# A change to a kernel

A Trainium2 kernel in Tile. Each change is traced through the code before it is run; then its result is given, and at the end why.

## The inputs

From the reference program:

~~~python
kernel_name = 'mk_flamingo_gated_d2_seqx_r4_b9f3e1'
~~~

The reference program's inputs, by name, type and shape:

~~~text
x: float32 [32, 112, 256]
ctx_512: float32 [32, 375, 128]
g_xattn: float32 [2]
g_ffn: float32 [2]
L0_xattn_Wq: float32 [256, 256]
L0_xattn_bq: float32 [256]
L0_xattn_Wk: float32 [128, 256]
L0_xattn_bk: float32 [256]
L0_xattn_Wv: float32 [128, 256]
L0_xattn_bv: float32 [256]
L0_xattn_Wo: float32 [256, 256]
L0_xattn_bo: float32 [256]
L0_ffn_wf: float32 [256, 256]
L0_ffn_uf: float32 [256, 256]
L0_ffn_bf: float32 [256]
L0_ffn_wi: float32 [256, 256]
L0_ffn_ui: float32 [256, 256]
L0_ffn_bi: float32 [256]
L0_ffn_wc: float32 [256, 256]
L0_ffn_uc: float32 [256, 256]
L0_ffn_bc: float32 [256]
L0_ffn_wo: float32 [256, 256]
L0_ffn_uo: float32 [256, 256]
L0_ffn_bo: float32 [256]
L0_ffn_in_c: float32 [256]
L1_xattn_Wq: float32 [256, 1024]
L1_xattn_Wk: float32 [128, 1024]
L1_xattn_Wv: float32 [128, 1024]
L1_xattn_Wo: float32 [1024, 256]
L1_xattn_bo: float32 [256]
L1_ffn_centroids: float32 [64, 256]
L1_ffn_expert_biases: float32 [64]
L1_ffn_Ws_up: float32 [256, 128]
L1_ffn_Ws_down: float32 [128, 256]
L1_ffn_W_up: float32 [64, 256, 128]
L1_ffn_W_down: float32 [64, 128, 256]
~~~

## The kernel

This version passes the check below. Parts that the changes do not touch are left out, as marked.

~~~python
from contextlib import ExitStack
import concourse.bass as bass
import concourse.tile as tile
from concourse import mybir
# ... lines 5 to 10 stand in the diff
PSUM = bass.MemoryType.PSUM
DRAM = bass.MemoryType.DRAM
B, S, D = 32, 112, 256
LKV, DC = 375, 128
NH = 16
KC, NKC = 125, 3
G = 4
NG = B // G
# ... lines 19 to 26 stand in the diff
R_BO0, R_BOF, R_BO1, R_EB, R_G = 0, 256, 512, 768, 832
NROW = 836
@with_exitstack
def flamingo_kernel(ctx: ExitStack, tc: tile.TileContext, a: dict, out: bass.AP):
    nc = tc.nc
    const = ctx.enter_context(tc.tile_pool(name="const", bufs=1))
    ident = const.tile([128, 128], F32, tag="ident", name="ident")
    make_identity(nc, ident)
    eps = const.tile([S, 1], F32, tag="eps", name="eps")
    nc.gpsimd.memset(eps, EPS)
    cols = const.tile([128, 14], F32, tag="cols", name="cols")
    nc.sync.dma_start(cols, a["cols"])
    rows = const.tile([S, NROW], F32, tag="rows", name="rows")
    nc.sync.dma_start(rows, a["rows"].partition_broadcast(S))
# ... lines 41 to 49 stand in the diff
        nc.vector.bn_aggr(stats[:, b, :], st)
    def inverse_std(tag):
        sd = small.tile([S, B], F32, tag="sd", name=f"sd_{tag}", bufs=1)
        nc.scalar.activation(sd, stats[:, :, 1], AF.Sqrt, bias=eps)
# ... lines 54 to 61 stand in the diff
                xn[:, j, :], xs[g][:, j, :], stats[:, b, 0:1], rstd[:, b : b + 1],
# ... lines 63 to 69 stand in the diff
                )
            nc.vector.tensor_copy(dst[:, c, :], pt)
    def add_gated(b, branch, gate):
        xb = xs[b // G][:, b % G, :]
        nc.vector.scalar_tensor_tensor(xb, branch, tg[:, gate : gate + 1], xb, ALU.mult, ALU.add)
        row_stats(b)
    def softmax_group(pools, tag, score):
        p = pools["p"].tile([S, G, LKV], F32, tag="p", name=f"p_{tag}")
        nmax = small.tile([S, 4], F32, tag="nmax", name=f"nmax_{tag}")
        tot = small.tile([S, 4], F32, tag="tot", name=f"tot_{tag}")
        for h in range(2):
            ps = pools["ps_s"].tile([S, 2, 512], F32, tag="s", name=f"ps_{tag}_{h}")
            for i in range(2):
                score(2 * h + i, ps[:, i, :LKV])
            nc.vector.tensor_reduce(
                nmax[:, 2 * h : 2 * h + 2], ps[:, :, :LKV], AX.X, ALU.max, negate=True
            )
            for i in range(2):
                j = 2 * h + i
                nc.scalar.activation(
                    p[:, j, :], ps[:, i, :LKV], AF.Exp,
                    bias=nmax[:, j : j + 1], accum_out=tot[:, j : j + 1],
                )
        inv = small.tile([S, 4], F32, tag="inv", name=f"inv_{tag}")
        nc.vector.reciprocal(inv, tot)
        for j in range(4):
            nc.vector.tensor_scalar(p[:, j, :], p[:, j, :], inv[:, j : j + 1], None, ALU.mult)
        return p
    def transposed_group(pools, tag, p, n):
        pT = pools["p"].tile([KC, NKC, 4 * S], F32, tag="pT", name=f"pT_{tag}")
        for kc in range(NKC):
            pt = pools["ps_t"].tile([KC, 4 * S], F32, tag="t", name=f"pt_{tag}_{kc}")
            for j in range(4):
                nc.tensor.transpose(
                    pt[:, j * S : (j + 1) * S], p[:, j, kc * KC : (kc + 1) * KC], ident[:S, :S]
                )
            if (n + kc) % 2:
                nc.scalar.copy(pT[:, kc, :], pt)
            else:
                nc.vector.tensor_copy(pT[:, kc, :], pt)
        return pT
    def output_rows(pools, tag, b, oT, w, nchunk, bias, gate):
        po = pools["ps_m"].tile([S, D], F32, tag="mm", name=f"po_{tag}_{b}")
        for c in range(nchunk):
            nc.tensor.matmul(
                po, oT[:, c, :], w[:, c, :], start=(c == 0), stop=(c == nchunk - 1)
            )
        t = work.tile([S, D], F32, tag="t", name=f"to_{tag}_{b}")
        nc.vector.tensor_tensor(t, po, rows[:, bias : bias + D], ALU.add)
        add_gated(b, t, gate)
    def run_attention(first, second):
        held = None
        for b in range(B):
            for g in range(4):
                p = first(b, g)
                if held is not None:
# ... lines 126 to 131 stand in the diff
        with ExitStack() as ph:
            wp = ph.enter_context(tc.tile_pool(name="w0", bufs=1))
            wq = wp.tile([128, 2, D], F32, tag="wq", name="wq0")
            wk = wp.tile([DC, D], F32, tag="wk", name="wk0")
            wv = wp.tile([DC, 2 * D], F32, tag="wv", name="wv0")
            wo = wp.tile([128, 2, D], F32, tag="wo", name="wo0")
            for g in range(NG):
                nc.sync.dma_start(
                    xs[g], a["x"][g * G : (g + 1) * G].rearrange("b s d -> s b d")
                )
                if g == 0:
                    nc.sync.dma_start(wq, a["wq0"].rearrange("(c p) m -> p c m", p=128))
                    nc.sync.dma_start(wk, a["wk0"])
                    nc.sync.dma_start(cts[0], a["ctxT"][:, 0:G, :])
                    nc.sync.dma_start(wv, a["wv0"])
                    nc.sync.dma_start(wo, a["wo0"].rearrange("(c p) m -> p c m", p=128))
            for g in range(1, NG):
                nc.sync.dma_start(cts[g], a["ctxT"][:, g * G : (g + 1) * G, :])
            par = wp.tile([128, 2], F32, tag="par", name="par")
            nc.vector.tensor_reduce(
                par, ident.rearrange("p (a r j) -> p r a j", r=2, j=16), AX.XY, ALU.add
            )
            nc.vector.tensor_scalar(par, par, 0.25, None, ALU.mult)
            pools = {
                "p": ph.enter_context(tc.tile_pool(name="p0", bufs=2)),
                "kv": ph.enter_context(tc.tile_pool(name="kv0", bufs=2)),
                "ps_s": ph.enter_context(tc.tile_pool(name="ps_s0", bufs=2, space=PSUM)),
                "ps_t": ph.enter_context(tc.tile_pool(name="ps_t0", bufs=2, space=PSUM)),
                "ps_m": ph.enter_context(tc.tile_pool(name="ps_m0", bufs=2, space=PSUM)),
            }
            kvp, ps_m = pools["kv"], pools["ps_m"]
            for b in range(B):
                row_stats(b)
            rstd = inverse_std("a0")
            live = {}
            def queries0(g):
                xT = kvp.tile([128, 2, GT], F32, tag="xT", name=f"xTa_{g}", bufs=1)
                normed_T(g, rstd, xT, ps_m, "a0")
                qm = kvp.tile([128, 2, 2, GT], F32, tag="qm", name=f"qm_{g}")
                for c in range(2):
                    pq = ps_m.tile([128, GT], F32, tag="mm", name=f"pq0_{g}_{c}")
                    for k in range(2):
                        nc.tensor.matmul(
                            pq, wq[:, k, c * 128 : (c + 1) * 128], xT[:, k, :],
                            start=(k == 0), stop=(k == 1),
                        )
                    for r in range(2):
                        nc.vector.tensor_scalar(
                            qm[:, c, r, :], pq, cols[:, C_BQ + c : C_BQ + c + 1],
                            par[:, r : r + 1], ALU.add, ALU.mult,
                        )
                live["q"] = qm
            def keys0(b):
                ct = cts[b // G][:, b % G, :]
                kT = kvp.tile([128, 2, LKV], F32, tag="kT", name=f"kT0_{b}")
                for c in range(2):
                    pk = ps_m.tile([128, LKV], F32, tag="mm", name=f"pk0_{b}_{c}")
# ... lines 189 to 194 left out
                v = kvp.tile([KC, NKC, 2 * D], F32, tag="v", name=f"v0_{b}")
                for kc in range(NKC):
                    pv = ps_m.tile([KC, 2 * D], F32, tag="mm", name=f"pv0_{b}_{kc}")
                    nc.tensor.matmul(
                        pv, ct[:, kc * KC : (kc + 1) * KC], wv, start=True, stop=True
                    )
                    nc.scalar.copy(v[:, kc, :], pv)
                oT = kvp.tile([128, 2, S], F32, tag="oT", name=f"oT0_{b}")
                live[b] = (kT, v, oT)
            def first0(b, g):
                if g == 0:
                    if b % G == 0:
                        queries0(b // G)
                    keys0(b)
                kT, qm, j0 = live[b][0], live["q"], (b % G) * S
                def score(j, dst):
                    h = 4 * g + j
                    c, r0 = h // 8, 32 * (h // 2 % 4)
                    nc.tensor.matmul(
                        dst, qm[r0 : r0 + 32, c, h % 2, j0 : j0 + S], kT[r0 : r0 + 32, c, :],
                        start=True, stop=True,
                    )
                return softmax_group(pools, f"a0_{b}_{g}", score)
            def second0(b, g, p):
                _, v, oT = live[b]
                pT = transposed_group(pools, f"a0_{b}_{g}", p, g)
                po = ps_m.tile([128, S], F32, tag="mm", name=f"pav0_{b}_{g}")
                c, base = g // 2, 64 * (g % 2)
                for i in range(2):
                    dst = po[base + 32 * i : base + 32 * i + 32, :]
                    for r in range(2):
                        j = 2 * i + r
                        h = 4 * g + j
                        for kc in range(NKC):
                            nc.tensor.matmul(
                                dst, v[:, kc, 32 * h : 32 * h + 32],
# ... lines 231 to 233 left out
                nc.vector.tensor_scalar(
                    oT[base : base + 64, c, :], po[base : base + 64, :],
                    cols[base : base + 64, C_BV + c : C_BV + c + 1], None, ALU.add,
                )
                if g == 3:
                    output_rows(pools, "a0", b, oT, wo, 2, R_BO0, 0)
                    del live[b]
            run_attention(first0, second0)
        with ExitStack() as ph:
            wp = ph.enter_context(tc.tile_pool(name="wr", bufs=1))
            wg = wp.tile([128, 2, 3 * D], F32, tag="wg", name="wg")
            ug = wp.tile([128, 2, 3 * D], F32, tag="ug", name="ug")
            wot = wp.tile([128, 2, D], F32, tag="wot", name="wot")
            uot = wp.tile([128, 2, D], F32, tag="uot", name="uot")
            for dst, name in ((wg, "wg"), (ug, "ug"), (wot, "wot"), (uot, "uot")):
                nc.sync.dma_start(dst, a[name].rearrange("(c p) m -> p c m", p=128))
            rp = ph.enter_context(tc.tile_pool(name="r", bufs=2))
            ps_g = ph.enter_context(tc.tile_pool(name="ps_g", bufs=2, space=PSUM))
            ps_m = ph.enter_context(tc.tile_pool(name="ps_mr", bufs=2, space=PSUM))
            rstd = inverse_std("r")
            xTs = []
            def norm_r(g):
                xT = wp.tile([128, 2, GT], F32, tag=f"xT{g}", name=f"xTr_{g}")
                normed_T(g, rstd, xT, ps_m, "r")
                xTs.append(xT)
            def from_x(t):
                ps = []
                for q in range(3):
                    pg = ps_g.tile([128, 2, S], F32, tag=f"g{q}", name=f"pg{q}_{t}")
                    for m in range(2):
                        for k in range(2):
                            nc.tensor.matmul(
                                pg[:, m, :], wg[:, k, q * D + m * 128 : q * D + m * 128 + 128],
                                xTs[t // G][:, k, (t % G) * S : (t % G + 1) * S],
                                start=(m == 0 and k == 0), stop=False, skip_group_check=True,
                            )
                    ps.append(pg)
                return ps
            cT = rp.tile([128, 2, S], F32, tag="c", name="c_init")
            nc.vector.tensor_copy(
                cT, cols[:, C_INC : C_INC + 2].unsqueeze(2).to_broadcast([128, 2, S])
# ... lines 275 to 277 left out
            for t in range(B):
                if t % G == 0 and t // G + 1 < NG:
                    norm_r(t // G + 1)
                gates = []
                for q in range(3):
                    for m in range(2):
                        for k in range(2):
                            nc.tensor.matmul(
                                ps[q][:, m, :],
                                ug[:, k, q * D + m * 128 : q * D + m * 128 + 128], cT[:, k, :],
                                start=False, stop=(m == 1 and k == 1), skip_group_check=True,
                            )
                    gt = rp.tile([128, 2, S], F32, tag=f"gate{q}", name=f"gate{q}_{t}")
                    for m in range(2):
                        nc.scalar.activation(
                            gt[:, m, :], ps[q][:, m, :], AF.Tanh if q == 0 else AF.Sigmoid,
                            bias=cols[:, C_BG + 2 * q + m : C_BG + 2 * q + m + 1],
                        )
                    gates.append(gt)
                if t + 1 < B:
                    ps = from_x(t + 1)
                tanh_g, sig_i, sig_f = gates
                nc.vector.tensor_tensor(tanh_g, tanh_g, sig_i, ALU.mult)
                nc.vector.tensor_tensor(sig_f, sig_f, cT, ALU.mult)
                cT = rp.tile([128, 2, S], F32, tag="c", name=f"c_{t}")
                nc.vector.tensor_tensor(cT, tanh_g, sig_f, ALU.add)
            pc = ps_m.tile([S, D], F32, tag="mm", name="pc")
            for k in range(2):
                nc.tensor.matmul(pc, cT[:, k, :], uot[:, k, :], start=(k == 0), stop=(k == 1))
            cterm = rp.tile([S, D], F32, tag="cterm", name="cterm", bufs=1)
            nc.vector.tensor_tensor(cterm, pc, rows[:, R_BOF : R_BOF + D], ALU.add)
            for t in range(B):
                po = ps_m.tile([S, D], F32, tag="mm", name=f"ph_{t}")
                for k in range(2):
                    nc.tensor.matmul(
                        po, xTs[t // G][:, k, (t % G) * S : (t % G + 1) * S], wot[:, k, :],
                        start=(k == 0), stop=(k == 1),
                    )
                h = work.tile([S, D], F32, tag="t", name=f"h_{t}")
                nc.vector.tensor_tensor(h, po, cterm, ALU.add)
                nc.scalar.activation(h, h, AF.Tanh)
                add_gated(t, h, 2)
        with ExitStack() as ph:
            wp = ph.enter_context(tc.tile_pool(name="w1", bufs=1))
            wq = wp.tile([128, 2, INNER], F32, tag="wq", name="wq1")
            wk = wp.tile([DC, INNER], F32, tag="wk", name="wk1")
            wv = wp.tile([DC, INNER], F32, tag="wv", name="wv1")
            wo = wp.tile([128, 8, D], F32, tag="wo", name="wo1")
            nc.sync.dma_start(wq, a["wq1"].rearrange("(c p) m -> p c m", p=128))
            nc.sync.dma_start(wk, a["wk1"])
            nc.sync.dma_start(wv, a["wv1"])
            nc.sync.dma_start(wo, a["wo1"].rearrange("(c p) m -> p c m", p=128))
            pools = {
                "p": ph.enter_context(tc.tile_pool(name="p1", bufs=2)),
                "kv": ph.enter_context(tc.tile_pool(name="kv1", bufs=2)),
                "ps_s": ph.enter_context(tc.tile_pool(name="ps_s1", bufs=2, space=PSUM)),
                "ps_t": ph.enter_context(tc.tile_pool(name="ps_t1", bufs=2, space=PSUM)),
# ... lines 335 to 340 stand in the diff
                if b % G == 0:
                    xT = kvp.tile([128, 2, GT], F32, tag="xT", name=f"xTb_{b}")
                    normed_T(b // G, rstd, xT, ps_m, "a1")
                    live["x"] = xT
                xT, t0 = live["x"], (b % G) * S
                qT = kvp.tile([128, 8, 2 * S], F32, tag="qT", name=f"qT1_{b}")
                for c in range(8):
                    pq = ps_m.tile([128, 2 * S], F32, tag="mm", name=f"pq1_{b}_{c}")
                    for k in range(2):
                        nc.tensor.matmul(
                            pq, wq[:, k, c * 128 : (c + 1) * 128], xT[:, k, t0 : t0 + 2 * S],
                            start=(k == 0), stop=(k == 1),
                        )
                    nc.vector.tensor_scalar(qT[:, c, :], pq, 0.125, None, ALU.mult)
                live["q"] = qT
            def first1(b, g):
                if g == 0:
                    if b % 2 == 0:
                        queries1(b)
                    live[b] = kvp.tile([128, 8, S], F32, tag="oT", name=f"oT1_{b}")
                ct = cts[b // G][:, b % G, :]
                kT = kvp.tile([128, 2, LKV], F32, tag="kT", name=f"kT1_{b}_{g}")
                for i in range(2):
                    c = 2 * g + i
                    pk = ps_m.tile([128, LKV], F32, tag="mm", name=f"pk1_{b}_{c}")
                    nc.tensor.matmul(
                        pk, wk[:, c * 128 : (c + 1) * 128], ct, start=True, stop=True
                    )
                    nc.scalar.copy(kT[:, i, :], pk)
                v = kvp.tile([KC, NKC, 256], F32, tag="v", name=f"v1_{b}_{g}")
                for kc in range(NKC):
                    pv = ps_m.tile([KC, 256], F32, tag="mm", name=f"pv1_{b}_{g}_{kc}")
                    nc.tensor.matmul(
                        pv, ct[:, kc * KC : (kc + 1) * KC], wv[:, g * 256 : (g + 1) * 256],
                        start=True, stop=True,
                    )
                    if kc == 1:
                        nc.vector.tensor_copy(v[:, kc, :], pv)
                    else:
                        nc.scalar.copy(v[:, kc, :], pv)
                qT, j0 = live["q"], (b % 2) * S
                def score(j, dst):
                    i, r0 = j // 2, 64 * (j % 2)
                    nc.tensor.matmul(
                        dst, qT[r0 : r0 + 64, 2 * g + i, j0 : j0 + S], kT[r0 : r0 + 64, i, :],
                        start=True, stop=True,
                    )
                return v, softmax_group(pools, f"a1_{b}_{g}", score)
            def second1(b, g, vp):
                v, p = vp
                pT = transposed_group(pools, f"a1_{b}_{g}", p, g)
                oT = live[b]
                po = ps_m.tile([128, 2, S], F32, tag="mm", name=f"pav1_{b}_{g}")
                for j in range(4):
                    r0 = 64 * (j % 2)
                    for kc in range(NKC):
                        nc.tensor.matmul(
                            po[r0 : r0 + 64, j // 2, :], v[:, kc, 64 * j : 64 * j + 64],
                            pT[:, kc, j * S : (j + 1) * S],
                            start=(kc == 0), stop=(kc == NKC - 1),
                        )
                nc.vector.tensor_copy(oT[:, 2 * g : 2 * g + 2, :], po)
# ... lines 403 to 523 stand in the diff
    from concourse.bass_utils import run_bass_kernel_spmd as run
    i = {k: np.asarray(v) for k, v in inputs.items()}
    def col(*names):
        return [i[n].reshape(2, 128).T for n in names]
    wv = i["L0_xattn_Wv"].reshape(DC, NH // 2, 2, 16)
    wv0 = np.zeros((DC, NH // 2, 2, 2, 16), np.float32)
    wv0[:, :, 0, 0] = wv[:, :, 0]
    wv0[:, :, 1, 1] = wv[:, :, 1]
    arrays = {
        "x": i["x"],
        "ctxT": i["ctx_512"].transpose(2, 0, 1),
        "cols": np.concatenate(
            col("L0_xattn_bq", "L0_xattn_bk", "L0_xattn_bv", "L0_ffn_in_c",
                "L0_ffn_bc", "L0_ffn_bi", "L0_ffn_bf"), 1),
        "rows": np.concatenate(
            [i[n] for n in ("L0_xattn_bo", "L0_ffn_bo", "L1_xattn_bo",
                            "L1_ffn_expert_biases", "g_xattn", "g_ffn")]),
        "wq0": i["L0_xattn_Wq"],
        "wk0": i["L0_xattn_Wk"],
        "wv0": wv0.reshape(DC, 2 * D),
        "wo0": i["L0_xattn_Wo"],
        "wg": np.concatenate([i["L0_ffn_wc"].T, i["L0_ffn_wi"].T, i["L0_ffn_wf"].T], 1),
        "ug": np.concatenate([i["L0_ffn_uc"].T, i["L0_ffn_ui"].T, i["L0_ffn_uf"].T], 1),
        "wot": i["L0_ffn_wo"].T,
        "uot": i["L0_ffn_uo"].T,
        "wq1": i["L1_xattn_Wq"],
        "wk1": i["L1_xattn_Wk"],
        "wv1": i["L1_xattn_Wv"],
        "wo1": i["L1_xattn_Wo"],
        "centT": i["L1_ffn_centroids"].T,
        "ws_up": i["L1_ffn_Ws_up"],
        "ws_down": i["L1_ffn_Ws_down"],
        "w_up": i["L1_ffn_W_up"].reshape(E, 2, 128, F).transpose(2, 0, 1, 3),
        "w_down": i["L1_ffn_W_down"].transpose(1, 0, 2),
    }
    arrays = {f"in_{k}": np.ascontiguousarray(v) for k, v in arrays.items()}
    nc = bacc.Bacc("TRN2", target_bir_lowering=False, num_devices=1)
    aps = {
        k[3:]: nc.dram_tensor(k, v.shape, mybir.dt.from_np(v.dtype), kind="ExternalInput").ap()
        for k, v in arrays.items()
    }
    out = nc.dram_tensor("out", (B, S, D), F32, kind="ExternalOutput").ap()
    with tile.TileContext(nc) as tc:
        flamingo_kernel(tc, aps, out)
    return run(nc, [arrays], core_ids=[0]).results[0]["out"]
~~~

## The check

Each version is built for the chip and then run in the instruction-level simulator with its race detector on. The run must end, and the outputs must be finite and agree with the reference within bounds. A version can fail by a data race, a semaphore race, a deadlock, NaN or inf, wrong values, a read of memory that it has not written, or a refusal by the build. The simulator fills memory that was never written with NaN and refuses most reads of bytes that still belong to an earlier tile. Tile gives a tile its slot at its first write; tiles of one tag take their slots in the order in which the code first writes them, while other ready work may be reordered; a deadlock over slots is found when the kernel is built.

## Change 1, to the kernel above

~~~diff
--- before.py
+++ after.py
@@ -5,6 +5,8 @@
 from concourse._compat import with_exitstack
 from concourse.masks import make_identity
 F32 = mybir.dt.float32
+BF16 = mybir.dt.bfloat16
+I32 = mybir.dt.int32
 AF = mybir.ActivationFunctionType
 ALU = mybir.AluOpType
 AX = mybir.AxisListType
@@ -19,8 +21,12 @@
 GT = G * S
 INNER = 1024
 E, F, TOPK = 64, 128, 8
-EC = 4
-CB = 2
+NT = B * S
+NBLK = (NT * TOPK + 127 * E) // 128
+NBLK += NBLK % 2
+EW = 2 * F + D
+P_SLOT, P_W, P_DST, PW = D, D + 8, D + 16, D + 24
+NOWHERE = 1.0e6
 EPS = 1e-5
 REPLACED = -3.0e38
 C_BQ, C_BK, C_BV, C_INC, C_BG = 0, 2, 4, 6, 8
@@ -41,9 +47,48 @@
     tg = const.tile([S, 4], F32, tag="tg", name="tg")
     nc.scalar.activation(tg, rows[:, R_G : R_G + 4], AF.Tanh)
     stats = const.tile([S, B, 2], F32, tag="stats", name="stats")
+    ones = const.tile([128, 128], F32, tag="ones", name="ones")
+    nc.gpsimd.memset(ones, 1.0)
+    ones16 = const.tile([S, S], BF16, tag="ones16", name="ones16")
+    nc.gpsimd.memset(ones16, 1.0)
+    earlier = const.tile([S, S], F32, tag="earlier", name="earlier")
+    nc.gpsimd.affine_select(
+        earlier, ones[:S, :S], [[1, S]], ALU.is_gt, 0.0, base=0, channel_multiplier=-1
+    )
+    earlier16 = const.tile([S, S], BF16, tag="earlier16", name="earlier16")
+    nc.vector.tensor_copy(earlier16, earlier)
+    count = const.tile([128, NBLK], I32, tag="count", name="count")
+    nc.gpsimd.iota(count, [[128, NBLK]], base=0, channel_multiplier=0)
+    steps = const.tile([128, NBLK], F32, tag="steps", name="steps")
+    nc.vector.tensor_copy(steps, count)
+    e_row32 = const.tile([S, E], I32, tag="e_row32", name="e_row32")
+    nc.gpsimd.iota(e_row32, [[NT, E]], base=1, channel_multiplier=0)
+    e_row = const.tile([S, E], F32, tag="e_row", name="e_row")
+    nc.vector.tensor_copy(e_row, e_row32)
+    e_col32 = const.tile([128, 1], I32, tag="e_col32", name="e_col32")
+    nc.gpsimd.iota(e_col32, [[0, 1]], base=0, channel_multiplier=1)
+    e_col = const.tile([128, 1], F32, tag="e_col", name="e_col")
+    nc.vector.tensor_copy(e_col, e_col32)
+    place32 = const.tile([S, G, TOPK], I32, tag="place32", name="place32")
+    nc.gpsimd.iota(place32, [[S * TOPK, G], [1, TOPK]], base=0, channel_multiplier=TOPK)
+    place = const.tile([S, G, TOPK], F32, tag="place", name="place")
+    nc.vector.tensor_copy(place, place32)
+    seen = const.tile([S, B + 1, E], BF16, tag="seen", name="seen")
+    nc.vector.memset(seen[:, 0, :], 0.0)
+    half = const.tile([S, G], F32, tag="half", name="half")
+    nc.gpsimd.memset(half, -0.5)
+    cent = const.tile([128, 2, E], F32, tag="cent", name="cent")
+    nc.sync.dma_start(cent, a["centT"].rearrange("(c p) e -> p c e", p=128))
+    dram = ctx.enter_context(tc.tile_pool(name="dram", bufs=1, space=DRAM))
+    xrows = dram.tile([E * NT + 128, PW], F32, tag="xrows", name="xrows")
+    yrows = dram.tile([NT * TOPK, D], F32, tag="yrows", name="yrows")
+    def disjoint(group, ins):
+        tc.declare_no_dep(ins.ins, group=group, reason="other rows")
+        tc.add_to_no_dep_group(group, ins.ins)
     xs = [const.tile([S, G, D], F32, tag=f"x{g}", name=f"x{g}") for g in range(NG)]
-    work = ctx.enter_context(tc.tile_pool(name="work", bufs=2))
     small = ctx.enter_context(tc.tile_pool(name="small", bufs=4))
+    attention = ExitStack()
+    work = attention.enter_context(tc.tile_pool(name="work", bufs=2))
     def row_stats(b):
         st = small.tile([S, 6], F32, tag="bn", name=f"bn_{b}")
         nc.vector.bn_stats(st, xs[b // G][:, b % G, :])
@@ -54,8 +99,8 @@
         rstd = small.tile([S, B], F32, tag="rstd", name=f"rstd_{tag}", bufs=2)
         nc.vector.reciprocal(rstd, sd)
         return rstd
-    def normed_T(g, rstd, dst, psum, tag):
-        xn = work.tile([S, G, D], F32, tag="xn", name=f"xn_{tag}_{g}")
+    def normed_T(g, rstd, dst, psum, tag, pool=None, ptag="mm"):
+        xn = (pool or work).tile([S, G, D], F32, tag="xn", name=f"xn_{tag}_{g}")
         for j in range(G):
             b = g * G + j
             nc.vector.tensor_scalar(
@@ -63,7 +108,7 @@
                 ALU.subtract, ALU.mult,
             )
         for c in range(2):
-            pt = psum.tile([128, GT], F32, tag="mm", name=f"ptx_{tag}_{g}_{c}")
+            pt = psum.tile([128, GT], F32, tag=ptag, name=f"ptx_{tag}_{g}_{c}")
             for j in range(G):
                 nc.tensor.transpose(
                     pt[:, j * S : (j + 1) * S], xn[:, j, c * 128 : (c + 1) * 128], ident[:S, :S]
@@ -126,6 +171,91 @@
                     second(*held)
                 held = (b, g, p)
         second(*held)
+    def route(g, pool, psum):
+        t0 = g * G
+        rs = small.tile([S, G], F32, tag="rs", name=f"rs_{g}")
+        nc.gpsimd.tensor_scalar(rs, stats[:, t0 : t0 + G, 1], EPS, None, ALU.add)
+        nc.gpsimd.tensor_tensor(rs, rs, half, ALU.pow)
+        row = pool.tile([S, G, PW], F32, tag="row", name=f"row_{g}")
+        for j in range(G):
+            nc.vector.tensor_scalar(
+                row[:, j, :D], xs[g][:, j, :], stats[:, t0 + j, 0:1], rs[:, j : j + 1],
+                ALU.subtract, ALU.mult,
+            )
+        xT = pool.tile([128, 2, GT], F32, tag="xTr", name=f"xTr_{g}", bufs=1)
+        for c in range(2):
+            pt = psum.tile([128, GT], F32, tag="mm", name=f"ptr_{g}_{c}")
+            for j in range(G):
+                nc.tensor.transpose(
+                    pt[:, j * S : (j + 1) * S], row[:, j, c * 128 : (c + 1) * 128], ident[:S, :S]
+                )
+            nc.vector.tensor_copy(xT[:, c, :], pt)
+        pa = psum.tile([S, G, E], F32, tag="mm", name=f"pa_{g}")
+        for j in range(G):
+            for k in range(2):
+                nc.tensor.matmul(
+                    pa[:, j, :], xT[:, k, j * S : (j + 1) * S], cent[:, k, :],
+                    start=(k == 0), stop=(k == 1),
+                )
+        def mat(name, dtype=F32):
+            return pool.tile([S, G, E], dtype, tag=name, name=f"{name}_{g}", bufs=1)
+        w, biased, rest, chosen, slot = (
+            mat("w"), mat("biased"), mat("rest"), mat("chosen", BF16), mat("slot")
+        )
+        nc.scalar.activation(w, pa, AF.Exp, scale=-1.0)
+        nc.vector.tensor_tensor(
+            biased, pa, rows[:, R_EB : R_EB + E].unsqueeze(1).to_broadcast([S, G, E]), ALU.add
+        )
+        nc.vector.tensor_scalar(w, w, 1.0, None, ALU.add)
+        nc.vector.reciprocal(w, w)
+        top = small.tile([S, G, TOPK], F32, tag="top", name=f"top_{g}")
+        for j in range(G):
+            nc.vector.max(top[:, j, :], biased[:, j, :])
+            nc.vector.match_replace(rest[:, j, :], top[:, j, :], biased[:, j, :], REPLACED)
+        nc.vector.tensor_tensor(chosen, rest, biased, ALU.not_equal)
+        nc.vector.tensor_tensor(w, w, chosen, ALU.mult)
+        tot = small.tile([S, G], F32, tag="wtot", name=f"wtot_{g}")
+        nc.vector.tensor_reduce(tot, w, AX.X, ALU.add)
+        nc.vector.tensor_scalar(tot, tot, 1e-8, None, ALU.add)
+        nc.vector.reciprocal(tot, tot)
+        nc.vector.tensor_tensor(w, w, tot.unsqueeze(2).to_broadcast([S, G, E]), ALU.mult)
+        pr = psum.tile([S, G, E], F32, tag="mm", name=f"pr_{g}")
+        for j in range(G):
+            nc.gpsimd.tensor_tensor(
+                seen[:, t0 + j + 1, :], seen[:, t0 + j, :], chosen[:, j, :], ALU.add
+            )
+            nc.tensor.matmul(pr[:, j, :], earlier16, chosen[:, j, :], start=True, stop=False)
+            nc.tensor.matmul(pr[:, j, :], ones16, seen[:, t0 + j, :], start=False, stop=True)
+        nc.vector.tensor_tensor(
+            slot, pr, e_row.unsqueeze(1).to_broadcast([S, G, E]), ALU.add
+        )
+        nc.vector.tensor_tensor(slot, slot, chosen, ALU.mult)
+        slots = small.tile([S, G, TOPK], F32, tag="slots", name=f"slots_{g}")
+        for j in range(G):
+            nc.vector.max(slots[:, j, :], slot[:, j, :])
+            pick = pool.tile([S, TOPK, E], F32, tag="pick", name=f"pick_{g}_{j}")
+            nc.vector.tensor_tensor(
+                pick, slot[:, j, :].unsqueeze(1).to_broadcast([S, TOPK, E]),
+                slots[:, j, :].unsqueeze(2).to_broadcast([S, TOPK, E]), ALU.is_equal,
+            )
+            nc.vector.tensor_tensor(
+                pick, pick, w[:, j, :].unsqueeze(1).to_broadcast([S, TOPK, E]), ALU.mult
+            )
+            nc.vector.tensor_reduce(row[:, j, P_W : P_W + 8], pick, AX.X, ALU.add)
+        nc.vector.tensor_scalar(row[:, :, P_SLOT : P_SLOT + 8], slots, -1.0, None, ALU.add)
+        nc.vector.tensor_scalar(
+            row[:, :, P_DST : P_DST + 8], place, float(g * GT * TOPK), None, ALU.add
+        )
+        at = small.tile([S, G, TOPK], I32, tag="at", name=f"at_{g}")
+        nc.vector.tensor_scalar(at, slots, -1.0, None, ALU.add)
+        for j in range(G):
+            for k in range(TOPK):
+                disjoint("xrows", nc.gpsimd.indirect_dma_start(
+                    out=xrows[:, :],
+                    out_offset=bass.IndirectOffsetOnAxis(ap=at[:, j, k : k + 1], axis=0),
+                    in_=row[:, j, :], in_offset=None,
+                    bounds_check=E * NT - 1, oob_is_err=False,
+                ))
     with ExitStack() as att:
         cpool = att.enter_context(tc.tile_pool(name="ctxT", bufs=1))
         cts = [cpool.tile([DC, G, LKV], F32, tag=f"c{g}", name=f"c{g}") for g in range(NG)]
@@ -335,6 +465,7 @@
                 "ps_m": ph.enter_context(tc.tile_pool(name="ps_m1", bufs=2, space=PSUM)),
             }
             kvp, ps_m = pools["kv"], pools["ps_m"]
+            rtp = ph.enter_context(tc.tile_pool(name="route", bufs=1))
             rstd = inverse_std("a1")
             live = {}
             def queries1(b):
@@ -403,121 +534,213 @@
                 if g == 3:
                     output_rows(pools, "a1", b, oT, wo, 8, R_BO1, 1)
                     del live[b]
+                    if b % G == G - 1:
+                        route(b // G, rtp, ps_m)
             run_attention(first1, second1)
-    wp = ctx.enter_context(tc.tile_pool(name="we", bufs=1))
-    cent = wp.tile([128, 2, E], F32, tag="cent", name="cent")
+    attention.close()
+    moe = ExitStack()
+    wp = moe.enter_context(tc.tile_pool(name="we", bufs=1))
     su = wp.tile([128, 2, F], F32, tag="su", name="su")
     sdn = wp.tile([F, D], F32, tag="sdn", name="sdn")
-    nc.sync.dma_start(cent, a["centT"].rearrange("(c p) e -> p c e", p=128))
     nc.sync.dma_start(su, a["ws_up"].rearrange("(c p) f -> p c f", p=128))
     nc.sync.dma_start(sdn, a["ws_down"])
-    ups, downs = [], []
-    for i in range(E // EC):
-        u = wp.tile([128, EC, 2, F], F32, tag=f"u{i}", name=f"u{i}")
-        d = wp.tile([F, EC, D], F32, tag=f"d{i}", name=f"d{i}")
-        nc.scalar.dma_start(u, a["w_up"][:, i * EC : (i + 1) * EC])
-        nc.scalar.dma_start(d, a["w_down"][:, i * EC : (i + 1) * EC])
-        ups.append(u)
-        downs.append(d)
-    ep = ctx.enter_context(tc.tile_pool(name="e", bufs=2))
-    dram = ctx.enter_context(tc.tile_pool(name="cw", bufs=2, space=DRAM))
-    ps_y = ctx.enter_context(tc.tile_pool(name="ps_y", bufs=2, space=PSUM))
-    ps_u = ctx.enter_context(tc.tile_pool(name="ps_u", bufs=2, space=PSUM))
-    ps_m = ctx.enter_context(tc.tile_pool(name="ps_me", bufs=2, space=PSUM))
+    wall = wp.tile([128, E * EW], F32, tag="wall", name="wall")
+    w_of = wall.rearrange("p (e c) -> p e c", c=EW)
+    for i in range(0, E, 8):
+        nc.scalar.dma_start(
+            w_of[:, i : i + 8, : 2 * F], a["w_up"][:, i : i + 8].rearrange("p e k f -> p e (k f)")
+        )
+        nc.scalar.dma_start(w_of[:, i : i + 8, 2 * F :], a["w_down"][:, i : i + 8])
+    ps_x = moe.enter_context(tc.tile_pool(name="ps_x", bufs=2, space=PSUM))
+    ps_h = moe.enter_context(tc.tile_pool(name="ps_h", bufs=2, space=PSUM))
+    ps_v = moe.enter_context(tc.tile_pool(name="ps_v", bufs=2, space=PSUM))
+    ps_y = moe.enter_context(tc.tile_pool(name="ps_y", bufs=2, space=PSUM))
+    w_at = wp.tile([128, NBLK], I32, tag="w_at", name="w_at")
+    x_at = wp.tile([128, NBLK], I32, tag="x_at", name="x_at")
+    first = wp.tile([128, NBLK], F32, tag="first", name="first")
+    nowhere = wp.tile([128, NBLK], F32, tag="nowhere", name="nowhere")
+    tables = ExitStack()
+    ep = tables.enter_context(tc.tile_pool(name="tables", bufs=1))
+    pc = ps_x.tile([E, 1], F32, tag="x", name="pc_n")
+    nc.tensor.matmul(pc, seen[:, B, :], ones16[:, 0:1], start=True, stop=True)
+    n_e = ep.tile([E, 1], F32, tag="n_e", name="n_e", bufs=1)
+    nc.vector.tensor_copy(n_e, pc)
+    above = ep.tile([E, NT // 128], F32, tag="above", name="above", bufs=1)
+    nc.vector.tensor_scalar(above, steps[:E, : NT // 128], n_e, None, ALU.is_lt)
+    blocks = ep.tile([E, 1], F32, tag="blocks", name="blocks", bufs=1)
+    nc.vector.tensor_reduce(blocks, above, AX.X, ALU.add)
+    pb = ps_x.tile([E, 1], F32, tag="x", name="pb_before")
+    nc.tensor.matmul(pb, earlier[:E, :E], blocks, start=True, stop=True)
+    before = ep.tile([E, 2], F32, tag="before", name="before", bufs=1)
+    nc.vector.tensor_copy(before[:, 0:1], pb)
+    nc.vector.tensor_tensor(before[:, 1:2], before[:, 0:1], blocks, ALU.add)
+    nc.vector.tensor_scalar(before, before, 128.0, None, ALU.mult)
+    is_e = ep.tile([E, NBLK], F32, tag="is_e", name="is_e", bufs=1)
+    past = ep.tile([E, NBLK], F32, tag="past", name="past", bufs=1)
+    nc.vector.tensor_scalar(is_e, steps[:E], before[:, 0:1], None, ALU.is_ge)
+    nc.vector.tensor_scalar(past, steps[:E], before[:, 1:2], None, ALU.is_ge)
+    nc.vector.tensor_tensor(is_e, is_e, past, ALU.subtract)
+    base = ep.tile([E, 3], F32, tag="base", name="base", bufs=1)
+    nc.vector.tensor_scalar(base[:, 0:1], e_col[:E], float(EW), None, ALU.mult)
+    nc.vector.scalar_tensor_tensor(
+        base[:, 1:2], e_col[:E], float(NT), before[:, 0:1], ALU.mult, ALU.subtract
+    )
+    nc.vector.tensor_tensor(base[:, 2:3], n_e, before[:, 0:1], ALU.add)
+    for i in range(3):
+        wide = ep.tile([E, 128], F32, tag="wide", name=f"wide_{i}", bufs=1)
+        nc.vector.tensor_scalar(wide, ones[:E], base[:, i : i + 1], None, ALU.mult)
+        pg = ps_x.tile([128, NBLK], F32, tag="x", name=f"pg_{i}")
+        nc.tensor.matmul(pg, wide, is_e, start=True, stop=True)
+        if i == 0:
+            nc.vector.tensor_copy(w_at, pg)
+        elif i == 1:
+            nc.vector.tensor_tensor(first, pg, steps, ALU.add)
+            nc.vector.tensor_copy(x_at, first)
+            nc.vector.tensor_scalar(first, first, e_col, None, ALU.add)
+        else:
+            nc.vector.tensor_tensor(nowhere, pg, steps, ALU.subtract)
+            nc.vector.tensor_scalar(nowhere, nowhere, e_col, None, ALU.is_le)
+            nc.vector.tensor_scalar(nowhere, nowhere, NOWHERE + 1, -1.0, ALU.mult, ALU.add)
+    tables.close()
+    shared = ExitStack()
+    ep = shared.enter_context(tc.tile_pool(name="shared", bufs=2))
     rstd = inverse_std("e")
-    def route(g):
-        xT = ep.tile([128, 2, GT], F32, tag="xT", name=f"xTe_{g}")
-        normed_T(g, rstd, xT, ps_m, "e")
-        pa = ps_m.tile([S, G, E], F32, tag="mm", name=f"pa_{g}")
-        for j in range(G):
+    for g in range(NG):
+        xT = ep.tile([128, 2, GT], F32, tag="xT", name=f"xTe_{g}", bufs=1)
+        normed_T(g, rstd, xT, ps_x, "e", ep, "x")
+        pu = ps_h.tile([F, GT], F32, tag="h", name=f"pu_{g}")
+        for k in range(2):
+            nc.tensor.matmul(pu, su[:, k, :], xT[:, k, :], start=(k == 0), stop=(k == 1))
+        h = ep.tile([F, GT], F32, tag="hs", name=f"hs_{g}")
+        nc.scalar.activation(h, pu, AF.Sigmoid)
+        nc.vector.tensor_tensor(h, pu, h, ALU.mult)
+        for j in range(0, G, 2):
+            po = ps_y.tile([S, 2, D], F32, tag="y", name=f"pos_{g}_{j}")
+            for i in range(2):
+                nc.tensor.matmul(
+                    po[:, i, :], h[:, (j + i) * S : (j + i + 1) * S], sdn, start=True, stop=True
+                )
+            xb = xs[g][:, j : j + 2, :]
+            nc.vector.scalar_tensor_tensor(xb, po, tg[:, 3:4], xb, ALU.mult, ALU.add)
+    shared.close()
+    ep = moe.enter_context(tc.tile_pool(name="blocks", bufs=2))
+    live = {}
+    def rows_in(n):
+        x = ep.tile([128, 2, PW], F32, tag="xblk", name=f"xblk_{n}", bufs=3)
+        for i in range(2):
+            at = nc.sync.value_load(
+                x_at[0:1, 2 * n + i : 2 * n + i + 1], min_val=0, max_val=E * NT
+            )
+            nc.sync.dma_start(x[:, i, :], xrows[bass.ds(at, 128), :])
+        mine = small.tile([128, 2, 8], F32, tag="mine", name=f"mine_{n}")
+        nc.vector.tensor_tensor(
+            mine, x[:, :, P_SLOT : P_SLOT + 8],
+            first[:, 2 * n : 2 * n + 2].unsqueeze(2).to_broadcast([128, 2, 8]), ALU.is_equal,
+        )
+        both = small.tile([128, 2, 2, 8], F32, tag="both", name=f"both_{n}")
+        nc.vector.tensor_tensor(
+            both, x[:, :, P_W : P_W + 16].rearrange("p i (a k) -> p i a k", k=8),
+            mine.unsqueeze(2).to_broadcast([128, 2, 2, 8]), ALU.mult,
+        )
+        own = small.tile([128, 2, 2], F32, tag="own", name=f"own_{n}")
+        nc.vector.tensor_reduce(own, both, AX.X, ALU.add)
+        dst = small.tile([128, 2], F32, tag="dst", name=f"dst_{n}")
+        nc.vector.tensor_tensor(dst, own[:, :, 1], nowhere[:, 2 * n : 2 * n + 2], ALU.max)
+        dst32 = small.tile([128, 2], I32, tag="dst32", name=f"dst32_{n}")
+        nc.vector.tensor_scalar(dst32, dst, NOWHERE, None, ALU.min)
+        live[n] = [x, own, dst32]
+    def turned(n):
+        x = live[n][0]
+        px = ps_x.tile([128, 2, 2, 128], F32, tag="x", name=f"px_{n}")
+        for i in range(2):
+            for k in range(2):
+                nc.tensor.transpose(px[:, i, k, :], x[:, i, k * 128 : (k + 1) * 128], ident)
+        xT = ep.tile([128, 2, 2, 128], F32, tag="xbT", name=f"xbT_{n}")
+        nc.scalar.copy(xT, px)
+        live[n].append(xT)
+    def up(n):
+        own, xT = live[n][1], live[n][3]
+        ph = ps_h.tile([128, 2, F], F32, tag="h", name=f"ph_{n}")
+        ats = []
+        for i in range(2):
+            at = nc.tensor.value_load(
+                w_at[0:1, 2 * n + i : 2 * n + i + 1], min_val=0, max_val=(E - 1) * EW
+            )
+            ats.append(at)
             for k in range(2):
                 nc.tensor.matmul(
-                    pa[:, j, :], xT[:, k, j * S : (j + 1) * S], cent[:, k, :],
+                    ph[:, i, :], xT[:, i, k, :], wall[:, bass.ds(at + k * F, F)],
                     start=(k == 0), stop=(k == 1),
                 )
-        biased = ep.tile([S, G, E], F32, tag="biased", name=f"biased_{g}", bufs=1)
-        rest = ep.tile([S, G, E], F32, tag="rest", name=f"rest_{g}", bufs=1)
-        w = ep.tile([S, G, E], F32, tag="w", name=f"w_{g}", bufs=1)
-        nc.scalar.activation(w, pa, AF.Sigmoid)
-        for j in range(G):
-            nc.vector.tensor_tensor(biased[:, j, :], pa[:, j, :], rows[:, R_EB : R_EB + E], ALU.add)
-        for j in range(G):
-            top = small.tile([S, TOPK], F32, tag="top", name=f"top_{g}_{j}")
-            nc.vector.max(top, biased[:, j, :])
-            nc.vector.match_replace(rest[:, j, :], top, biased[:, j, :], REPLACED)
-        nc.vector.tensor_tensor(rest, rest, biased, ALU.not_equal)
-        nc.vector.tensor_tensor(w, w, rest, ALU.mult)
-        tot = small.tile([S, G], F32, tag="wtot", name=f"wtot_{g}")
-        nc.vector.tensor_reduce(tot, w, AX.X, ALU.add)
-        nc.vector.tensor_scalar(tot, tot, 1e-8, None, ALU.add)
-        nc.vector.reciprocal(tot, tot)
-        pw = ps_m.tile([E, GT], F32, tag="mm", name=f"pw_{g}")
-        for j in range(G):
-            nc.vector.tensor_scalar(w[:, j, :], w[:, j, :], tot[:, j : j + 1], None, ALU.mult)
-            nc.tensor.transpose(pw[:, j * S : (j + 1) * S], w[:, j, :], ident[:S, :S])
-        wT = ep.tile([E, GT], F32, tag="wT", name=f"wT_{g}", bufs=1)
-        nc.vector.tensor_copy(wT, pw)
-        cw = dram.tile([E, GT], F32, tag="cw", name=f"cw_{g}")
-        nc.sync.dma_start(cw, wT)
-        return xT, cw
-    def token_weights(g, cw, e):
-        t = ep.tile([128, CB, GT], F32, tag="cwb", name=f"cwb_{g}_{e}")
-        nc.sync.dma_start(t, cw[e : e + CB, :].partition_broadcast(128))
-        return t
-    def expert_up(g, e, xT, weights):
-        w = su if e == E else ups[e // EC][:, e % EC]
-        pu = ps_u.tile([F, GT], F32, tag="u", name=f"pu_{g}_{e}")
-        for k in range(2):
-            nc.tensor.matmul(pu, w[:, k, :], xT[:, k, :], start=(k == 0), stop=(k == 1))
-        h = ep.tile([F, GT], F32, tag="h", name=f"h_{g}_{e}", bufs=3)
-        nc.scalar.activation(h, pu, AF.Sigmoid)
-        nc.vector.tensor_tensor(h, pu, h, ALU.mult)
-        if weights is not None:
-            nc.vector.tensor_tensor(h, h, weights[:, e % CB, :], ALU.mult)
-        return h
-    def expert_down(e, h, ys, first, last):
-        w = sdn if e == E else downs[e // EC][:, e % EC]
-        for c in range(2):
-            nc.tensor.matmul(ys[c], w[:, c * 128 : (c + 1) * 128], h, start=first, stop=last)
-    def finish(g, ys):
-        yT = ep.tile([128, 2, GT], F32, tag="yT", name=f"yT_{g}", bufs=1)
-        for c in range(2):
-            nc.vector.tensor_copy(yT[:, c, :], ys[c])
-        for j in range(G):
-            po = ps_m.tile([S, D], F32, tag="mm", name=f"poe_{g}_{j}")
-            for c in range(2):
-                nc.tensor.transpose(
-                    po[:, c * 128 : (c + 1) * 128], yT[:, c, j * S : (j + 1) * S], ident
-                )
-            xb = xs[g][:, j, :]
-            nc.vector.scalar_tensor_tensor(xb, po, tg[:, 3:4], xb, ALU.mult, ALU.add)
-        nc.gpsimd.dma_start(
-            out[g * G : (g + 1) * G].rearrange("b s d -> s b d"), xs[g]
+        s = ep.tile([128, 2, F], F32, tag="s", name=f"s_{n}")
+        nc.scalar.activation(s, ph, AF.Sigmoid)
+        h = ep.tile([128, 2, F], F32, tag="h", name=f"h_{n}")
+        for i in range(2):
+            nc.vector.scalar_tensor_tensor(
+                h[:, i, :], ph[:, i, :], own[:, i, 0:1], s[:, i, :], ALU.mult, ALU.mult
+            )
+        live[n] += [h, ats]
+    def hidden_turned(n):
+        h = live[n][4]
+        pv = ps_v.tile([F, 2, 128], F32, tag="v", name=f"pv_{n}")
+        for i in range(2):
+            nc.tensor.transpose(pv[:, i, :], h[:, i, :], ident)
+        hT = ep.tile([F, 2, 128], F32, tag="hT", name=f"hT_{n}")
+        nc.vector.tensor_copy(hT, pv)
+        live[n].append(hT)
+    def down(n):
+        _, _, dst32, _, _, ats, hT = live.pop(n)
+        py = ps_y.tile([128, 2, D], F32, tag="y", name=f"py_{n}")
+        for i in range(2):
+            nc.tensor.matmul(
+                py[:, i, :], hT[:, i, :], wall[:, bass.ds(ats[i] + 2 * F, D)],
+                start=True, stop=True,
+            )
+        y = ep.tile([128, 2, D], F32, tag="yblk", name=f"yblk_{n}", bufs=3)
+        if n % 2:
+            nc.scalar.copy(y, py)
+        else:
+            nc.vector.tensor_copy(y, py)
+        for i in range(2):
+            disjoint("yrows", nc.gpsimd.indirect_dma_start(
+                out=yrows[:, :],
+                out_offset=bass.IndirectOffsetOnAxis(ap=dst32[:, i : i + 1], axis=0),
+                in_=y[:, i, :], in_offset=None,
+                bounds_check=NT * TOPK - 1, oob_is_err=False,
+            ))
+    N = NBLK // 2
+    order = ExitStack()
+    order.enter_context(tc.manual_schedule(engines={nc.tensor.engine, nc.sync.engine}))
+    for n in range(N + 3):
+        if n == 0:
+            rows_in(0)
+            rows_in(1)
+        if n + 2 < N:
+            rows_in(n + 2)
+        if n < N:
+            turned(n)
+        if 0 <= n - 1 < N:
+            up(n - 1)
+        if 0 <= n - 2 < N:
+            hidden_turned(n - 2)
+        if 0 <= n - 3 < N:
+            down(n - 3)
+    order.close()
+    moe.close()
+    ep = ctx.enter_context(tc.tile_pool(name="sum", bufs=3))
+    for b in range(B):
+        y = ep.tile([S, TOPK, D], F32, tag="y8", name=f"y8_{b}")
+        nc.sync.dma_start(
+            y, yrows[b * S * TOPK : (b + 1) * S * TOPK, :].rearrange("(p k) d -> p k d", k=TOPK)
         )
-    order = [E, *range(E)]
-    routed = route(0)
-    done = None
-    for g in range(NG):
-        xT, cw = routed
-        ys = [ps_y.tile([128, GT], F32, tag=f"y{c}", name=f"y{c}_{g}") for c in range(2)]
-        held, weights = None, None
-        coming = token_weights(g, cw, 0)
-        for n, e in enumerate(order):
-            if e < E and e % CB == 0:
-                weights = coming
-                if e + CB < E:
-                    coming = token_weights(g, cw, e + CB)
-            h = expert_up(g, e, xT, None if e == E else weights)
-            if held is not None:
-                expert_down(*held, ys, n == 1, False)
-            held = (e, h)
-            if n == 4 and done is not None:
-                finish(*done)
-            if n == 32 and g + 1 < NG:
-                routed = route(g + 1)
-        expert_down(*held, ys, False, True)
-        done = (g, ys)
-    finish(*done)
+        nc.vector.tensor_tensor(y[:, 0:4], y[:, 0:4], y[:, 4:8], ALU.add)
+        nc.vector.tensor_tensor(y[:, 0:2], y[:, 0:2], y[:, 2:4], ALU.add)
+        nc.vector.tensor_tensor(y[:, 0], y[:, 0], y[:, 1], ALU.add)
+        xb = xs[b // G][:, b % G, :]
+        nc.vector.scalar_tensor_tensor(xb, y[:, 0], tg[:, 3:4], xb, ALU.mult, ALU.add)
+        if b % G == G - 1:
+            g = b // G
+            nc.scalar.dma_start(out[g * G : (g + 1) * G].rearrange("b s d -> s b d"), xs[g])
 def kernel(**inputs):
     import numpy as np
     import concourse.bacc as bacc
~~~

### Trace

1. Hunks in order.
   - Constants: NT=3584; NBLK=(28672+8128)//128=287, made even, 288; EW=512; PW=280.
   - New const tiles: ones, ones16, earlier, earlier16, count/steps, e_row, e_col, place, seen, half, cent.
   - DRAM tiles: `xrows` [229504, 280] and `yrows` [28672, 256]. The helper `disjoint` drops dependencies inside a group.
   - `work` moves into the stack `attention`. `normed_T` takes a pool and a PSUM tag.
   - `route` computes gating, slots and weights, then scatters token rows into `xrows`. It is called after the last batch of each group in phase 1, from the pool `route` and PSUM tag mm.
   - The tail is replaced: weights in `wall`, block tables, shared expert, block loop under `manual_schedule`, scatter to `yrows`, final sum.

2. SBUF in phase 1, within a few KiB of the limit, so in bytes.
   - const: 46336 (xs 32768, seen 4224, rows 3360, two 1152 tables, the rest small).
   - small: 3840. work: 10240. ctxT: 48000. w1: 24576. p1: 22784. kv1: 40832.
   - route: 4480+3584+4·1024+512+2048=14720.
   - Total 211328, against about 208 KiB usable. It fits by about 1,500.

3. SBUF in the block loop.
   - const and small: 50176. `we`: 131072+2048+4·1152=137728.
   - blocks: xblk 3·2240, xbT 2·2048, s, h and hT 2·1024 each, yblk 3·2048, so 23104.
   - Total 211008; fits. The tables and shared pools are smaller (shared is 15360).
   - PSUM: four pools of two one-bank slots make 8 banks. `px` is 512 fp32, exactly one bank.

4. Are slots right? `earlier16` has 1 where column > partition, so as lhsT it counts tokens of smaller index. `ones16` against `seen[:, t0 + j, :]` adds earlier batches. `seen` column 0 is memset, and later columns are written before their use. Counts per partition reach 32, exact in bf16. The `pr` groups run one after another (start then stop per j), and a later start clears only bits. Slots are e·3584+1+rank, at most 229376, below 2^24. Chosen ones are at least 1 and the others are 0, so the top 8 are the chosen experts. Each (expert, rank) is distinct, so the scatters hit different rows and `disjoint` is truthful.

5. Do reads of `xrows` still wait for the scatters? The plain load `xrows[bass.ds(at, 128), :]` is in no group; the declaration is made on the scatter instructions and the group is joined only by scatters. The dependency from scatter to load remains. The internals of that call are not printed.

6. Block tables. An expert with n_e=450 has `above` true for steps 0,128,256,384, so 4 blocks. `before` is the exclusive sum times 128. `x_at` = 3584·e − before + step, the row at which the block starts. `nowhere` gives 1e6 for p at or past the remaining count, else −1. A trailing block with is_e=0 gets negative remaining and all rows go nowhere. The blocks needed are at most 287, so 288 suffice. The largest start leaves 128 rows within the 229504 allocated.

7. Which bytes does a block load touch? `nc.sync.dma_start(x[:, i, :], xrows[bass.ds(at, 128), :])` takes all 128 rows, always. Who wrote them? The only writer of `xrows` is the scatter in `route`, one row per (token, chosen expert), 28672 rows in all. Expert e has rows e·3584 to e·3584+n_e−1. With n_e=450 the fourth block starts at rank 384 and reads ranks 384 to 511; ranks 450 to 511 have no writer. No memset or DMA initializes the tile. Every expert whose count is not a multiple of 128 has such a tail; 64 routed counts all being multiples is not credible. A trailing block n with is_e=0 starts at row 128·n of the table, which can also lie past a written prefix.

8. Does a line shield it? `nowhere` and `oob_is_err=False` drop the output rows of that tail, so the final sum would not see them. They act after the load. The tail in `x` still goes through `is_equal`, through `both` (NaN·0 is NaN), into `own`, through the transposes, the up matmul and Sigmoid. `nc.vector.tensor_tensor(dst, own[:, :, 1], nowhere...)` would even take max of NaN with 1e6. Masking comes too late: the unwritten DRAM rows have already been read.

9. Slot order in the loop: at trip n `rows_in(n + 2)` first writes `dst32` into the slot of n−2, read by `down(n - 2)` at trip n+1. Is that a cycle? Only `nc.tensor.engine` and `nc.sync.engine` are manually ordered; VectorE work may overtake. Tensor work up to `down(n - 2)` needs no `dst32(n+2)`, and the loads need only xblk, whose three slots are freed by `turned(n - 1)` and the VectorE reads. No cycle shows. xbT, h and hT have two live tiles for two slots. Middle trip 70 and the last trips drain the same way.

10. `yrows`: every (token, k) has one destination, place + 3584·g, so all 28672 rows are written before the final loads. PSUM is touched only by TensorE, VectorE and ScalarE; `route`'s GpSimd work (`pow`, `seen` add) is in SBUF, as the Trainium skill's PSUM page requires.

11. Weighing: space, slots and ordering close. The full-width load over partially filled expert regions does not, and is met on any realistic routing and every schedule. Its first effect is a read of unwritten DRAM; NaN spreading through `own` and the matmuls is the second face of it. The forecast is failure by reading memory never written, with NaN as the alternative label.

Verdict before the run: it reads memory that it has not written, or goes out of bounds (chance of passing: 17 in 100).

### Result

The version produced NaN or inf.

~~~text
NonfiniteError: xrows_104 has 20720 nan elements, 57.8125%
~~~

## Trying a fix

Step 7 found this: `rows_in` reads 128 rows of `xrows`, but scatters fill only part. The message's 20720 over 57.8125% gives 35840 = 128·280 elements, so 74 of 128 rows were unwritten. The repair must write every row beforehand, because trailing blocks also read arbitrary rows.

~~~diff
--- before.py
+++ after.py
@@ -278,4 +278,14 @@
             for g in range(1, NG):
                 nc.sync.dma_start(cts[g], a["ctxT"][:, g * G : (g + 1) * G, :])
+            zero = wp.tile([128, NT // 256 * PW], F32, tag="zero", name="zero")
+            nc.vector.memset(zero, 0.0)
+            for i in range(2 * E):
+                nc.sync.dma_start(
+                    xrows[i * (NT // 2) : (i + 1) * (NT // 2), :].rearrange(
+                        "(p r) c -> p (r c)", p=128
+                    ),
+                    zero,
+                )
+            nc.sync.dma_start(xrows[E * NT : E * NT + 128, :], zero[:, :PW])
             par = wp.tile([128, 2], F32, tag="par", name="par")
             nc.vector.tensor_reduce(
~~~

The 128 fills of 1792 rows plus one of 128 cover all 229504 rows. They are outside the group "xrows", so the scatters should wait for them. `zero` takes 15680 bytes in phase 0, where printed tiles total about 176400 of about 212,800. Zero tails stay finite, and `nowhere` drops their output. The risks are the many dependencies on one DRAM tile and a second fault in the block loop that never ran to its end. Chance of passing: 73 in 100.

The patched version passed the check.

The pass confirms that filling the table before the scatters removes the NaN; it does not show which block failed, nor was it run on a chip. The patch cures the fault, trailing blocks included. "also read arbitrary rows" is wrong: trailing block n starts at row 128·n. "must write every row beforehand" asks too much for the same reason: the rows that the loads take would be enough, and the patch also fills rows that no block loads.

## Why change 1 failed

The rule that decides is the check's: never-written memory holds NaN, DRAM rows included. A load needs a writer for every row that it takes, whatever a later mask drops.

Before the change nothing was gathered by expert. `nc.sync.dma_start(cw, wT)` wrote the whole of `cw` before any slice of it was read, and the experts took their inputs from `xT`, written in full.

On a chip, finite leftovers would be dropped through `nowhere`. NaN leftovers meet the ALU max and the identity transposes; harm is unclear, not run.

The trace in hindsight. The forecast of a failure and its mechanism was right; the label in the verdict, a read of unwritten memory, was not the one reported, while step 11's alternative, NaN, was. Steps 7 and 8 decided it, and they hold. The message names `xrows` itself, so the NaNs were met in the loaded rows and no downstream spread is needed to explain it. Step 2 is off by 128: a `ctxT` tile of 6000 bytes is padded to 6016, as step 2 itself does for `p`, so the pool takes 48128, the total is 211456 and the margin is about 1,400; the conclusion that it fits stands. The result settles the assumption in step 7 that partial blocks occur. It does not settle step 8's remark on max of NaN with 1e6. Step 5 rested on an unprinted call's behaviour. The patched version passed, so no second fault showed behind the first.

To carry over. When a change gathers rows into per-expert regions and reads them back in fixed blocks of 128, check that every row of the last partial block and of surplus blocks has a writer; a mask on the output does not cover the load.
